# A change to a kernel

A Trainium2 kernel in raw Bass. Each change is traced through the code before it is run; then its result is given, and at the end why.

## The inputs

From the reference program:

~~~python
kernel_name = 'mk_cond_resid_d4_seqx_r8_183e9a'
~~~

The reference program's inputs, by name, type and shape:

~~~text
x: float32 [8, 128, 512]
itok_Bx16_0_63: int32 [8, 16]
itok_B_207_1644: int32 [8]
itok_B_0_4: int32 [8]
itok_B_0_7: int32 [8]
itok_B_2_6: int32 [8]
L0_cond_Wq: float32 [4096, 512]
L0_cond_Wk: float32 [1024, 512]
L0_cond_Wv: float32 [1024, 512]
L0_cond_Wo: float32 [512, 4096]
L0_cond_q_norm_w: float32 [128]
L0_cond_k_norm_w: float32 [128]
L0_cond_k_cache: float32 [64, 32, 8, 128]
L0_cond_v_cache: float32 [64, 32, 8, 128]
L1_cond_weight: float32 [512, 512]
L1_cond_lora_A: float32 [5, 512, 32]
L1_cond_lora_B_w: float32 [512, 32]
L2_cond_W: float32 [512, 512]
L2_cond_Wr: float32 [8, 512]
L2_cond_A: float32 [8, 16, 512]
L2_cond_B: float32 [8, 512, 16]
L3_cond_W_gate: float32 [1376, 512]
L3_cond_W_up: float32 [1376, 512]
L3_cond_W_down: float32 [512, 1376]
L3_cond_A_gate: float32 [1, 16, 16, 512]
L3_cond_B_gate: float32 [1, 16, 1376, 16]
L3_cond_A_up: float32 [1, 16, 16, 512]
L3_cond_B_up: float32 [1, 16, 1376, 16]
L3_cond_A_down: float32 [1, 16, 16, 1376]
L3_cond_B_down: float32 [1, 16, 512, 16]
~~~

## The kernel

This version passes the check below. Parts that the changes do not touch are left out, as marked.

~~~python
from contextlib import ExitStack
import numpy as np
import concourse.bass as bass
from concourse import mybir
F32 = mybir.dt.float32
F32R = mybir.dt.float32r
I32 = mybir.dt.int32
ALU = mybir.AluOpType
ACT = mybir.ActivationFunctionType
P = 128
B, S, HID = 8, 128, 512
D, HQ, HK = 128, 32, 8
REP = HQ // HK
# ... lines 14 to 17 left out
HALF = KEYS // 2
DC = HID // P
NT = HK * B
GW = (REP * DC + 2 * DC + REP * DC) * P
PIECES = 8
PW = GW // PIECES
WKV = REP * DC * P
WWO = WKV + 2 * DC * P
QKV_PIECES = -(-WWO // PW)
# ... lines 27 to 35 left out
BR = B * R3
# ... lines 37 to 39 left out
HB = B // 2
HT = HB * S
FW = (DC + 1) * P * 2 + HID + P
GU, DN = slice(0, 1280), slice(1280, 1920)
# ... lines 44 to 46 left out
def build(nc, t, out):
    ctx = ExitStack()
    with ctx:
        def sb(name, shape, dt=F32, where=ctx):
            return where.enter_context(nc.sbuf_tensor(name, shape, dt))
        def sem(name):
            return ctx.enter_context(nc.semaphore(name))
        ident = sb("ident", [P, P])
        spare = sb("spare", [P, 16])
        acc = sb("acc", [P, B, HID])
        banks = ctx.enter_context(nc.psum_tensor("banks", [P, 8, 512], F32))
        score_ps = [banks[:, 0:2, :], banks[:, 2:4, :]]
        pt_ps = banks[:, 4:6, :].rearrange("p a n -> p (a n)")[:, 0:KEYS]
        q_ps = banks[:, 6, :]
        misc_ps = banks[:, 7, :]
        kt_ps = banks[:, 0:2, :].rearrange("p a n -> p (a n)")[:, 0:KEYS]
# ... lines 63 to 102 left out
        w2_pair = sb("w2_pair", [P, 2, DC, HID], F32R)
        d_b = sb("d_b", [P, HID])
        b1_raw = sb("b1_raw", [P, HID])
        w1_pair = sb("w1_pair", [P, 2, DC, HID], F32R)
        a1_pair = sb("a1_pair", [P, 2, DC, P], F32R)
        gu_b = sb("gu_b", [P, 2, FP])
        d_a = sb("d_a", [P, FT, BR])
# ... lines 110 to 115 stand in the diff
        ra_pair = sb("ra_pair", [P, 2, DC, E + ER], F32R, where=mix)
        b2_raw = sb("b2_raw", [P, HID], where=mix)
        b2_pair = sb("b2_pair", [P, 2, HID], F32R, where=mix)
# ... lines 119 to 122 left out
        x2t_pair = sb("x2t_pair", [P, 2, DC, P], F32R, where=mix)
# ... lines 124 to 130 left out
        lbias = sb("lbias", [P, B, E], where=mix)
# ... lines 132 to 136 left out
        expl = sb("expl", [P, E], where=mix)
        gate = sb("gate", [P, E], where=mix)
        gsum = sb("gsum", [P, 1], where=mix)
# ... lines 140 to 150 stand in the diff
        act_pair = [sb(f"act_pair{i}", [P, 2, HT], F32R) for i in range(2)]
        ffn_bank = [banks[:, j, :] for j in range(HB)]
        t_ps, g_ps, u_ps, tg_ps = (banks[:, j, :] for j in range(4, 8))
        s_const = sem("s_const")
        s_trig = sem("s_trig")
        s_acc0 = sem("s_acc0")
# ... lines 157 to 160 left out
        w_hi, w_lo = sem("w_hi"), sem("w_lo")
# ... lines 162 to 199 left out
        w1_hi, w1_lo, w2_hi, w2_lo = sem("w1_hi"), sem("w1_lo"), sem("w2_hi"), sem("w2_lo")
# ... lines 201 to 203 left out
        lang_done, lbias_done = sem("lang_done"), sem("lbias_done")
# ... lines 205 to 209 left out
        gates = sem("gates")
# ... lines 211 to 215 left out
        x3_done, x3t_done, x3t_hi, x3t_lo = sem("x3_done"), sem("x3t_done"), sem("x3t_hi"), sem("x3t_lo")
        s_gu = [sem(f"s_gu{i}") for i in range(2)]
        s_dn = [sem(f"s_dn{i}") for i in range(2)]
        gu_hi, gu_lo = sem("gu_hi"), sem("gu_lo")
        dn_hi, dn_lo = sem("dn_hi"), sem("dn_lo")
        ga_got, ga_hi, ga_lo = sem("ga_got"), sem("ga_hi"), sem("ga_lo")
        db_hi, db_lo = sem("db_hi"), sem("db_lo")
        tg_done, tg_own, tg_hi, tg_lo = sem("tg_done"), sem("tg_own"), sem("tg_hi"), sem("tg_lo")
        g_done, u_done = sem("g_done"), sem("u_done")
# ... lines 225 to 227 left out
        td_own, td_hi, td_lo = sem("td_own"), sem("td_hi"), sem("td_lo")
        ffn_done, ffn_added = sem("ffn_done"), sem("ffn_added")
        block = ctx.enter_context(nc.Block())
        def product(e, dst, lhs, rhs, first, last):
            e.matmul(dst, lhs(0), rhs(0), start=first, stop=False)
            e.matmul(dst, lhs(0), rhs(1), start=False, stop=False)
            return e.matmul(dst, lhs(1), rhs(0), start=False, stop=last)
        def steps(e, step):
            step(0, 0)
            with e.Fori(0, (NT - PIECES - 2) // 2) as i:
                step(2 * i + 1, 1)
                step(2 * i + 2, 0)
            step(NT - PIECES - 1, 1)
            with e.Fori(0, (PIECES - 2) // 2) as i:
                step(2 * i + NT - PIECES, 0, w=False)
                step(2 * i + NT - PIECES + 1, 1, w=False)
            step(NT - 2, 0, x=False, w=False)
            step(NT - 1, 1, x=False, w=False, nxt=False)
        def tiles(e, half, step):
            odd = (half * FT) % 2
# ... lines 248 to 252 left out
        def settle(e, k):
            e.tensor_tensor(spare[:, k:k + 1], ident[:, 0:1], ident[:, 0:1], ALU.mult)
        @block.sync
        def _(sp):
            def load_x(n, par):
                sp.dma_start(x_raw[:, par, :], t["xT"][ds(n % B), :, :].rearrange("a p n -> p (a n)")).then_inc(s_xin[par], 16)
            def load_w(m, par):
                sp.dma_start(w_raw[:, par, :], t["w_att"][ds(m), :, :].rearrange("a p n -> p (a n)")).then_inc(s_win[par], 16)
            def load_kv(n, par, used=False):
                g, b = n // B, n % B
                _, pages = nc.values_load_multi_w_load_instructions(
                    t["pages"][ds(b), :], engines=[sp.engine], min_val=0, max_val=PAGES - 1,
                    skip_runtime_bounds_check_because="page numbers are below PAGES")
                if used:
                    sp.wait_ge(v_lo, n - 1)
                    sp.wait_ge(kt_done, n - 1)
                for j, page in enumerate(pages):
                    a = PSIZE * (j % 4)
                    sp.dma_start(kv_raw[a:a + PSIZE, par, j // 4, :],
                                 t["kv"][ds(g), ds(page), :, :].rearrange("g a s n -> s (g a n)")).then_inc(s_kvin[par], 16)
            load_x(0, 0)
            load_w(0, 0)
            load_w(1, 1)
# ... lines 276 to 278 left out
            _, lengths = nc.values_load_multi_w_load_instructions(
                t["seqlens"].unsqueeze(0), engines=[sp.engine], min_val=0, max_val=POS_END - 1,
                skip_runtime_bounds_check_because="cache lengths are below POS_END")
            for m in range(2, 4):
                sp.wait_ge(w_lo, m - 1)
                load_w(m, m % 2)
# ... lines 285 to 303 stand in the diff
                    load_w(n + 1 + PIECES, 1 - par)
                if x:
                    sp.wait_ge(x_lo, n + 2)
                    load_x(n + 3, 1 - par)
                load_kv(n + 2, par, True)
            last_w = NT - PIECES - 1
# ... lines 310 to 313 left out
            for n in range(last_w, NT - 2):
                step(n, n % 2, x=n + 3 < NT, w=False)
                if n == NT - PIECES + 1:
                    _, labels = nc.values_load_multi_w_load_instructions(
                        t["label"].unsqueeze(0), engines=[sp.engine], min_val=0, max_val=4,
                        skip_runtime_bounds_check_because="indices of block 1's LoRA are below 5")
                    sp.wait_ge(added, NT - PIECES)
# ... lines 321 to 325 left out
            _, loras = nc.values_load_multi_w_load_instructions(
                t["lora"].unsqueeze(0), engines=[sp.engine], min_val=0, max_val=15,
# ... lines 328 to 335 left out
            sp.dma_start(own_rows[:], t["own"]).then_inc(s_small, 16)
            for b in range(B):
                rows = slice(b * R3, (b + 1) * R3)
                for k in range(2):
                    sp.dma_start(gu_a[:, k, b, :], t["gu_a"][k, ds(loras[b]), :, :].rearrange("a p n -> p (a n)")).then_inc(s_ffs, 16)
                    sp.dma_start(gu_b[rows, k, :], t["gu_b"][k, ds(loras[b]), :, :].rearrange("a r n -> r (a n)")).then_inc(s_ffs, 16)
# ... lines 342 to 348 stand in the diff
                    sp.dma_start(raw[:, lo:hi], t["fw"][src, ds(ft), :, :].rearrange("a p n -> p (a n)")).then_inc(done, 16)
                if not (isinstance(m, int) and m < 2):
                    sp.wait_ge(gu_lo, m - 1)
                load(F_GATE, F_GATE_B, 0, s_gu[par])
                load(F_UP, F_UP_B, 1, s_gu[par])
                sp.dma_start(raw[:, F_GATE_B:F_GATE_B + P], gu_b[:, 0, ds(ft * P, P)]).then_inc(s_gu[par], 16)
                sp.dma_start(raw[:, F_UP_B:F_UP_B + P], gu_b[:, 1, ds(ft * P, P)]).then_inc(s_gu[par], 16)
                if not (isinstance(m, int) and m < 2):
# ... lines 357 to 363 stand in the diff
                tiles(sp, half, lambda ft, par: load_fw(half * FT + ft, ft, par))
            for b in range(B):
                sp.wait_ge(ffn_added, b + 1)
                sp.dma_start(out[b], acc[:, b, :]).then_inc(stored, 16)
            sp.wait_ge(stored, 16 * B)
        @block.gpsimd
        def _(pool):
# ... lines 371 to 374 left out
            def w_low(m, par):
                at = (m % (2 * PIECES)) * PW
                pool.wait_ge(w_hi, m + 1)
                pool.tensor_tensor(w_pair[:, 1, ds(at, PW)], w_raw[:, par, :],
                                   w_pair[:, 0, ds(at, PW)].bitcast(F32), ALU.subtract).then_inc(w_lo, 1)
# ... lines 380 to 397 left out
                h = D // 2
                pool.tensor_tensor(q_cos[:, :, 0:h], q_cos[:, :, 0:h], q_sin[:, :, h:D], ALU.add)
                pool.tensor_tensor(q_cos[:, :, h:D], q_cos[:, :, h:D], q_sin[:, :, 0:h], ALU.add).then_inc(q_rot, 1)
# ... lines 401 to 417 stand in the diff
                    q_norm(n + 1, 1 - par)
                if x:
                    x_low(n + 2, par)
                if w:
                    w_low(n + PIECES, par)
            steps(pool, step)
            pool.wait_ge(added, NT - PIECES)
# ... lines 425 to 432 left out
            def fw_low(m, par, cols, hi_sem, lo_sem):
                pool.wait_ge(hi_sem, m + 1)
                pool.tensor_tensor(fw_pair[par][:, 1, cols], fw_raw[par][:, cols], fw_pair[par][:, 0, cols].bitcast(F32),
                                   ALU.subtract).then_inc(lo_sem, 1)
            def ff_step(m, par):
                fw_low(m, par, GU, gu_hi, gu_lo)
                fw_low(m - 1, 1 - par, DN, dn_hi, dn_lo)
            fw_low(0, 0, GU, gu_hi, gu_lo)
            for half in range(2):
                if half:
                    ff_step(FT, FT % 2)
                tiles(pool, half, lambda ft, par: ff_step(half * FT + ft, par))
            fw_low(2 * FT - 1, 1, DN, dn_hi, dn_lo)
        @block.scalar
        def _(act):
            def copy_q(n):
                act.wait_ge(q_done, n + 1)
                if not (isinstance(n, int) and n == 0):
                    act.wait_ge(q_mul, 2 * n)
                act.activation(q_sb[:].rearrange("p h d -> p (h d)"), q_ps, ACT.Copy).then_inc(q_copied, 1)
            def square_q(n):
                act.wait_ge(q_copied, n + 1)
                for h in range(REP):
                    last = act.activation(q_ps[:, h * D:(h + 1) * D], q_sb[:, h, :], ACT.Square, accum_out=q_ss[:, h:h + 1])
                last.then_inc(q_sq, 1)
            def copy_kv(n, par):
                act.wait_ge(kvp_done, n + 1)
                if not (isinstance(n, int) and n < 2):
                    act.wait_ge(v_lo, n - 1)
                    act.wait_ge(kt_done, n - 1)
                act.activation(kv_raw[:, par, KC - 1, :], misc_ps[:, 0:2 * D], ACT.Copy).then_inc(kv_copied, 1)
                act.wait_ge(kv_copied, n + 1)
                act.activation(squares[:], kv_raw[:, par, KC - 1, 0:D], ACT.Square, accum_out=k_ss[:]).then_inc(k_sq, 1)
            def x_high(n, par):
                act.wait_ge(s_xin[par], 16 * (n // 2 + 1))
                if not (isinstance(n, int) and n < 2):
                    act.wait_ge(kvp_done, n - 1)
                act.activation(x_pair[par][:, 0], x_raw[:, par, :].rearrange("p (c n) -> p c n", c=DC),
                               ACT.Copy).then_inc(x_hi, 1)
            def v_high(n, par):
                act.wait_ge(s_kvin[par], 16 * NPP * (n // 2 + 1))
                if not (isinstance(n, int) and n < 2):
                    act.wait_ge(pv_done, n - 1)
                act.activation(v_pair[par][:, 0], kv_raw[:, par, :, D:2 * D], ACT.Copy).then_inc(v_hi, 1)
            def qt_high(n):
                act.wait_ge(qt_done, n + 1)
                act.activation(qt_pair[:, 0].rearrange("p h n -> p (h n)"), q_ps, ACT.Copy).then_inc(qt_hi, 1)
            def kt_high(n):
                act.wait_ge(kt_done, n + 1)
                act.activation(kt_pair[:, 0], kt_ps, ACT.Copy).then_inc(kt_hi, 1)
            def o_high(n):
                act.wait_ge(pv_done, n + 1)
                act.activation(o_pair[:, 0].rearrange("p h n -> p (h n)"), misc_ps, ACT.Copy).then_inc(o_hi, 1)
            def pt_high(n, h):
                act.wait_ge(t_done, REP * n + h + 1)
                act.activation(pt_pair[:, 0, h].rearrange("p c n -> p (c n)"), pt_ps, ACT.Copy).then_inc(pt_hi, 1)
# ... lines 489 to 493 left out
            def step(n, par, x=True, w=True, nxt=True):
                first = isinstance(n, int) and n == 0
# ... lines 496 to 498 left out
                if not first:
# ... lines 500 to 504 left out
                if nxt:
                    copy_q(n + 1)
                pt_high(n, 1)
                if nxt:
# ... lines 509 to 512 left out
                if nxt:
# ... lines 514 to 525 left out
            act.activation(w1_pair[:, 0].rearrange("p c n -> p (c n)"), w1_raw[:], ACT.Copy).then_inc(w1_hi, 1)
            o_high(NT - 1)
            def to_high(dst, src, done, count, hi_sem, scale=1.0):
                act.wait_ge(done, count)
                act.activation(dst, src, ACT.Copy, scale=scale).then_inc(hi_sem, 1)
            def x1t_high(b):
                to_high(x1t_pair[:, 0].rearrange("p c n -> p (c n)"), banks[:, 0, :], x1t_done, b + 1, x1t_hi)
            def x2t_high(b):
                to_high(x2t_pair[:, 0].rearrange("p c n -> p (c n)"), banks[:, 3, :], x2t_done, b + 1, x2t_hi)
            def low_high(b):
                to_high(low_pair[:, 0], banks[0:R1, 1, 0:P], low_done, b + 1, low_hi, LORA1_SCALE)
            def keep(x_sb, b, done, kept):
                to_high(acc[:, ds(b), :].rearrange("p b n -> p (b n)"), x_sb[:], done, b + 1, kept)
            def stage(b, nxt=True, after=True):
                act.wait_ge(gates, GSTEPS * b + 2)
                act.activation(expl[:], logits[:], ACT.Exp).then_inc(exp_done, 1)
                if nxt:
                    low_high(b + 1)
                    keep(x2_sb, b + 1, x2_done, x2_kept)
# ... lines 545 to 550 stand in the diff
                to_high(x3t_pair[:, 0, :, ds(b * S, S)], banks[:, 7, :].rearrange("p (c n) -> p c n", c=DC),
                        x3t_done, b + 1, x3t_hi)
            x1t_high(0)
            to_high(b1_pair[:, 0], b1_raw[0:R1], s_b1, 16, b1_hi)
            low_high(0)
            act.wait_ge(s_small, 16 * 6)
            act.activation(ra_pair[:, 0], ra_raw[:], ACT.Copy)
            act.activation(b2_pair[:, 0], b2_raw[:], ACT.Copy).then_inc(sm_hi, 1)
            to_high(w2_pair[:, 0].rearrange("p c n -> p (c n)"), w2_raw[:], s_w2, 16, w2_hi)
# ... lines 560 to 579 stand in the diff
                    act.wait_ge(down_done, m - 1)
                act.activation(fw_pair[par][:, 0, DN], fw_raw[par][:, DN], ACT.Copy).then_inc(dn_hi, 1)
            def swish(m, par):
# ... lines 583 to 596 stand in the diff
            lora_high(tg_pair[0], tg_own, 3, tg_hi)
            lora_high(td_pair, td_own, 1, td_hi)
            lora_high(tg_pair[1], tg_own, 4, tg_hi)
# ... lines 600 to 602 left out
            lora_high(td_pair, td_own, 2, td_hi)
        @block.vector
        def _(dve):
            def q_rope(n, k):
                if k == 0:
                    dve.wait_ge(q_copied, n + 1)
                    if not (isinstance(n, int) and n == 0):
                        dve.wait_ge(qt_done, n)
                dve.tensor_tensor((q_cos, q_sin)[k][:], q_sb[:], tabs[:, ds(n % B), k, :].broadcast_to([P, REP, D]),
                                  ALU.mult).then_inc(q_mul, 1)
            def k_rope(n, par):
                dve.wait_ge(k_rsd, n + 1)
                for k, dst in enumerate((k_cos, k_sin)):
                    dve.scalar_tensor_tensor(out=dst[:], in0=kv_raw[:, par, KC - 1, 0:D], scalar=k_rs[:, 0:1],
                                             in1=tabs[:, ds(n % B), 2 + k, :].rearrange("p a d -> p (a d)"),
                                             op0=ALU.mult, op1=ALU.mult).then_inc(k_mul, 1)
# ... lines 619 to 623 left out
            def low(hi_sem, count, pair, src, lo_sem):
                dve.wait_ge(hi_sem, count)
                dve.tensor_tensor(pair[1], src, pair[0].bitcast(F32), ALU.subtract).then_inc(lo_sem, 1)
            def qt_low(n):
                low(qt_hi, n + 1, [qt_pair[:, k].rearrange("p h n -> p (h n)") for k in range(2)], q_ps, qt_lo)
            def kt_low(n):
                low(kt_hi, n + 1, [kt_pair[:, k] for k in range(2)], kt_ps, kt_lo)
            def o_low(n):
                low(o_hi, n + 1, [o_pair[:, k].rearrange("p h n -> p (h n)") for k in range(2)], misc_ps, o_lo)
            def pt_low(n, h):
                low(pt_hi, REP * n + h + 1, [pt_pair[:, k, h].rearrange("p c n -> p (c n)") for k in range(2)],
                    pt_ps, pt_lo)
            def mask_max(n, par, h):
# ... lines 637 to 639 left out
                if not (isinstance(n, int) and n == 0):
# ... lines 641 to 649 left out
                dve.tensor_scalar(nbias[:, h:h + 1], smax[:, h:h + 1], q_rs[par][:, h:h + 1], -1.0,
                                  ALU.mult, ALU.mult).then_inc(biased, 1)
            def normalise(n, h):
# ... lines 653 to 655 left out
                dve.tensor_scalar(prob[:, h, :], prob[:, h, :], rsum[:, h:h + 1], None,
                                  ALU.mult).then_inc(normed, 1)
            def make_mask(n, par):
                if not (isinstance(n, int) and n < 2):
                    dve.wait_ge(masked, REP * (n - 1))
                dve.tensor_scalar(mask[:, par, 0:CACHE], iota[:], seq_f[:, ds(n % B)], NEG, ALU.is_ge,
                                  ALU.mult).then_inc(mask_done, 1)
            def w_high(m, par):
                dve.wait_ge(s_win[par], 16 * (m // 2 + 1))
                if not (isinstance(m, int) and m < PIECES):
                    dve.wait_ge(kvp_done, m - PIECES + 1)
                dve.tensor_scalar(w_pair[:, 0, ds((m % (2 * PIECES)) * PW, PW)], w_raw[:, par, :], 1.0, None,
                                  ALU.mult).then_inc(w_hi, 1)
            def add_attention(n):
# ... lines 670 to 676 stand in the diff
            cos, sin = trig[:, :, 0:h], trig[:, :, h:D]
            for k in range(2):
                scale = 1.0 if k == 0 else float(D) ** 0.5
                for j, (src, sign, tab) in enumerate(((cos, 1, 0), (cos, 1, 0), (sin, 1, 1), (sin, -1, 1))):
                    half = slice(h * (j % 2), h * (j % 2) + h)
                    last = dve.scalar_tensor_tensor(
# ... lines 683 to 689 stand in the diff
            dve.wait_ge(halves, 1)
            make_mask(0, 0)
            dve.wait_ge(tab_done, 1)
            q_rope(0, 0)
            q_rope(0, 1)
# ... lines 695 to 708 stand in the diff
                    o_low(n - 1)
                mask_max(n, par, 2)
                pt_low(n, 0)
                normalise(n, 2)
                if w:
                    w_high(n + PIECES, par)
                if nxt:
                    q_rope(n + 1, 0)
                pt_low(n, 1)
                if nxt:
                    q_rope(n + 1, 1)
                mask_max(n, par, 3)
                if nxt:
# ... lines 722 to 724 left out
                if nxt:
                    qt_low(n + 1)
                    kt_low(n + 1)
                if not first:
                    add_attention(n - 1)
                pt_low(n, 3)
                if first:
                    dve.wait_ge(s_acc0, 16)
# ... lines 733 to 735 left out
            low(w1_hi, 1, [flat(w1_pair[:, k]) for k in range(2)], w1_raw[:], w1_lo)
            o_low(NT - 1)
            add_attention(NT - 1)
            def begin_a(b):
                if isinstance(b, int) and b == 0:
# ... lines 741 to 745 left out
                dve.tensor_scalar(a1_pair[:, 0, :, 0:R1], a1_raw[:, ds(b), :, :].rearrange("p b c r -> p (b c) r"),
                                  1.0, None, ALU.mult).then_inc(a1_hi, 1)
                dve.tensor_scalar(x1_sb[:], acc[:, ds(b), :].rearrange("p b n -> p (b n)"), 1.0, None,
                                  ALU.mult).then_inc(x1_done, 1)
            def x1t_low(b):
                low(x1t_hi, b + 1, [flat(x1t_pair[:, k]) for k in range(2)], banks[:, 0, :], x1t_lo)
            def lora1_low(b):
                dve.wait_ge(low_hi, b + 1)
                dve.scalar_tensor_tensor(out=low_pair[:, 1], in0=banks[0:R1, 1, 0:P], scalar=LORA1_SCALE,
                                         in1=low_pair[:, 0].bitcast(F32), op0=ALU.mult,
                                         op1=ALU.subtract).then_inc(low_lo, 1)
            def end_a(b):
                dve.wait_ge(y1_done, b + 1)
                if not (isinstance(b, int) and b == 0):
                    dve.wait_ge(x2_kept, b)
                dve.tensor_tensor(x2_sb[:], banks[:, 2, :], x1_sb[:], ALU.add).then_inc(x2_done, 1)
            def gate_start(b):
                n = GSTEPS * b
                dve.wait_ge(hl_done, b + 1)
                dve.tensor_tensor(logits[:], banks[:, 4, 0:E], lbias[:, ds(b), :].rearrange("p b e -> p (b e)"),
# ... lines 766 to 770 left out
            def gate_end(b):
                n = GSTEPS * b
                every = logits[:].unsqueeze(1).broadcast_to([P, E, E])
                own = logits[:].unsqueeze(2).broadcast_to([P, E, E])
                dve.wait_ge(gates, n + 2)
                dve.tensor_tensor(above[:], every, own, ALU.is_gt)
                dve.tensor_tensor(equal[:], every, own, ALU.is_equal).then_inc(gates, 1)
                dve.wait_ge(gates, n + 3)
                dve.tensor_tensor(equal[:], equal[:], lower[:], ALU.mult).then_inc(gates, 1)
# ... lines 780 to 785 left out
                dve.scalar_tensor_tensor(out=gate[:], in0=rank[:], scalar=1.5, in1=expl[:], op0=ALU.is_lt,
                                         op1=ALU.mult).then_inc(gates, 1)
# ... lines 788 to 792 left out
                dve.tensor_scalar(gate[:], gate[:], grec[:], LORA2_SCALE, ALU.mult, ALU.mult).then_inc(gates, 1)
                dve.wait_ge(gates, n + 10)
                dve.tensor_tensor(hg[:], banks[:, 4, E:E + ER].rearrange("p (e r) -> p e r", e=E),
                                  gate[:].unsqueeze(2).broadcast_to([P, E, R2]), ALU.mult).then_inc(gates, 1)
            def end_b(b):
                dve.wait_ge(y2_done, b + 1)
                dve.wait_ge(x2_kept, b + 1)
                if not (isinstance(b, int) and b == 0):
                    dve.wait_ge(x3_kept, b)
                dve.tensor_tensor(x3_sb[:], banks[:, 6, :], acc[:, ds(b), :].rearrange("p b n -> p (b n)"),
                                  ALU.add).then_inc(x3_done, 1)
            def x2t_low(b):
                low(x2t_hi, b + 1, [flat(x2t_pair[:, k]) for k in range(2)], banks[:, 3, :], x2t_lo)
            def stage(b, nxt=True, after=True):
                gate_start(b)
                gate_end(b)
                if nxt:
# ... lines 810 to 815 stand in the diff
                    x2t_low(b + 1)
                end_b(b)
                if after:
# ... lines 819 to 824 stand in the diff
            lora1_low(0)
            dve.wait_ge(sm_hi, 1)
            dve.tensor_tensor(ra_pair[:, 1], ra_raw[:], ra_pair[:, 0].bitcast(F32), ALU.subtract)
# ... lines 828 to 833 left out
            dve.wait_ge(lang_done, 1)
            for b in range(B):
                last = dve.tensor_scalar(lbias[:, b, :], experts[:], lang_f[:, b:b + 1], LANG_BIAS,
                                         ALU.is_equal, ALU.mult)
            last.then_inc(lbias_done, 1)
# ... lines 839 to 859 stand in the diff
                dve.wait_ge(gsig_done, m + 1)
                dve.wait_ge(u_done, m + 1)
                if not (isinstance(m, int) and m == 0):
# ... lines 863 to 874 stand in the diff
                own(t_ps, half).then_inc(td_own, 1)
                low(td_hi, half + 1, [td_pair[:, j] for j in range(2)], own_f.rearrange("p b n -> p (b n)"), td_lo)
            def add_ffn(half):
# ... lines 878 to 890 stand in the diff
            down_lora(1, (tg_lo, 4))
            add_ffn(1)
        @block.tensor
        def _(pe):
            def group_at(n):
                return ((n // B) % 2) * GW
            def project_q(n, par, part):
                if part == 0:
                    pe.wait_ge(x_lo, n + 1)
                    pe.wait_ge(w_lo, (n // B) * PIECES + QKV_PIECES)
                    if not (isinstance(n, int) and n == 0):
                        pe.wait_ge(qt_lo, n)
                at = group_at(n)
                for c in range(2 * part, 2 * part + 2):
                    last = product(pe, q_ps, lambda k: x_pair[par][:, k, c, :],
                                   lambda k: w_pair[:, k, ds(at + c * REP * P, REP * P)], c == 0, c == DC - 1)
                if part == 1:
                    last.then_inc(q_done, 1)
            def project_kv(n, par):
                if isinstance(n, int) and n == 1:
                    pe.wait_ge(kv_copied, 1)
                elif not (isinstance(n, int) and n == 0):
                    pe.wait_ge(o_lo, n - 1)
                at = group_at(n) + WKV
                for c in range(DC):
                    last = product(pe, misc_ps[:, 0:2 * D], lambda k: x_pair[par][:, k, c, :],
                                   lambda k: w_pair[:, k, ds(at + c * 2 * D, 2 * D)], c == 0, c == DC - 1)
                last.then_inc(kvp_done, 1)
            def transpose_q(n):
                pe.wait_ge(q_rot, n + 1)
                pe.wait_ge(q_sq, n + 1)
                for h in range(REP):
                    last = pe.transpose(q_ps[:, h * P:(h + 1) * P], q_cos[:, h, :], ident[:])
                last.then_inc(qt_done, 1)
            def transpose_cached_k(n, par):
                pe.wait_ge(s_kvin[par], 16 * NPP * (n // 2 + 1))
                if not (isinstance(n, int) and n == 0):
# ... lines 928 to 933 left out
            def scores(n, h):
# ... lines 935 to 937 left out
                elif h > 1:
                    pe.wait_ge(masked, REP * n + h - 1)
                elif not (isinstance(n, int) and n == 0):
                    pe.wait_ge(masked, REP * n)
                for a in range(2):
                    last = product(pe, score_ps[h % 2][:, a, 0:HALF], lambda k: qt_pair[:, k, h, :],
                                   lambda k: kt_pair[:, k, a * HALF:(a + 1) * HALF], True, True)
                last.then_inc(scored, 1)
            def transpose_p(n, h):
                pe.wait_ge(normed, REP * n + h + 1)
                if not (isinstance(n, int) and n == 0 and h == 0):
                    pe.wait_ge(pt_lo, REP * n + h)
                for c in range(KC):
                    last = pe.transpose(pt_ps[:, c * P:(c + 1) * P], prob[:, h, c * P:(c + 1) * P], ident[:])
                last.then_inc(t_done, 1)
            def values(n, par):
                pe.wait_ge(pt_lo, REP * (n + 1))
                pe.wait_ge(v_lo, n + 1)
                for c in range(KC):
                    last = product(pe, misc_ps.rearrange("p (h n) -> p h n", h=REP),
                                   lambda k: v_pair[par][:, k, c, :], lambda k: pt_pair[:, k, :, c, :],
                                   c == 0, c == KC - 1)
                last.then_inc(pv_done, 1)
            def project_out(n, part, steady=True):
                if part == 0:
# ... lines 963 to 965 left out
                    pe.wait_ge(w_lo, (n // B) * PIECES + PIECES)
                at = group_at(n) + WWO
                for h in range(2 * part, 2 * part + 2):
                    last = product(pe, misc_ps, lambda k: o_pair[:, k, h, :],
                                   lambda k: w_pair[:, k, ds(at + h * HID, HID)], h == 0, h == REP - 1)
                if part == 1:
                    last.then_inc(wo_done, 1)
            def step(n, par, x=True, w=True, nxt=True):
                first = isinstance(n, int) and n == 0
                scores(n, 0)
                scores(n, 1)
                if not first:
# ... lines 978 to 980 left out
                if nxt:
# ... lines 982 to 984 left out
                if nxt:
# ... lines 986 to 988 left out
                if not first:
                    project_out(n - 1, 0, nxt)
                if nxt:
# ... lines 992 to 994 left out
                if not first:
# ... lines 996 to 1008 left out
            def transpose4(bank, src):
                for c in range(DC):
                    last = pe.transpose(bank[:, c * P:(c + 1) * P], src[:, c * P:(c + 1) * P], ident[:])
                return last
            def linear(dst, xt, w, stop):
                for c in range(DC):
                    last = product(pe, dst, lambda k: xt[:, k, c, :], lambda k: w[:, k, c, :], c == 0,
                                   stop and c == DC - 1)
                return last
            def x1_transpose(b):
                pe.wait_ge(x1_done, b + 1)
                transpose4(banks[:, 0, :], x1_sb).then_inc(x1t_done, 1)
            def lora1(b):
                pe.wait_ge(x1t_lo, b + 1)
                pe.wait_ge(a1_lo, b + 1)
                for c in range(DC):
                    last = product(pe, banks[:, 1, 0:P], lambda k: a1_pair[:, k, c, :], lambda k: x1t_pair[:, k, c, :],
                                   c == 0, c == DC - 1)
                last.then_inc(low_done, 1)
            def block1(b):
                linear(banks[:, 2, :], x1t_pair, w1_pair, False)
                pe.wait_ge(low_lo, b + 1)
                product(pe, banks[:, 2, :], lambda k: low_pair[:, k, :], lambda k: b1_pair[:, k, :],
                        False, True).then_inc(y1_done, 1)
# ... lines 1033 to 1049 stand in the diff
                if after:
                    x1_transpose(b + 2)
                pe.wait_ge(x3_done, b + 1)
                transpose4(banks[:, 7, :], x3_sb).then_inc(x3t_done, 1)
            x1_transpose(0)
            lora1(0)
            pe.wait_ge(w1_lo, 1)
            pe.wait_ge(b1_lo, 1)
            block1(0)
# ... lines 1059 to 1081 stand in the diff
                                                             (1, u_ps, F_UP, F_UP_B, act_done, u_done)):
                    if not (isinstance(m, int) and m == 0):
                        pe.wait_ge(sem_read, m)
                    for c in range(DC):
                        product(pe, dst, lambda j: fw_pair[par][:, j, at + c * P:at + (c + 1) * P],
                                lambda j: x3t_pair[:, j, c, tokens(half)], c == 0, False)
                    if isinstance(m, int) and m == half * FT:
                        pe.wait_ge(tg_lo, 2 * half + k + 1)
                    product(pe, dst, lambda j: fw_pair[par][:, j, at_b:at_b + P], lambda j: tg_pair[k][:, j, :],
                            False, True).then_inc(sem_done, 1)
# ... lines 1092 to 1097 stand in the diff
                for j in range(HB):
                    product(pe, ffn_bank[j], lambda k: act_pair[par][:, k, j * S:(j + 1) * S],
                            lambda k: fw_pair[par][:, k, F_DOWN:F_DOWN_A], start, False)
                product(pe, t_ps, lambda k: fw_pair[par][:, k, F_DOWN_A:FW], lambda k: act_pair[par][:, k, :],
                        start, stop).then_inc(down_done, 1)
            def down_lora(half):
                pe.wait_ge(td_lo, half + 1)
                for j in range(HB):
                    product(pe, ffn_bank[j], lambda k: td_pair[:, k, j * S:(j + 1) * S], lambda k: db_pair[:, k, :],
                            False, True).then_inc(ffn_done, 1)
            def ff_tiles(half):
                def ff_step(ft, par):
# ... lines 1110 to 1117 stand in the diff
            down(FT - 1, (FT - 1) % 2, stop=True)
            gate_up_lora(1, 1)
            gate_up(1, FT, FT % 2)
            pe.wait_ge(db_lo, 1)
# ... lines 1122 to 1125 left out
def rope_rows():
    inv = (1.0 / 10000.0 ** (np.arange(0, D, 2, dtype=np.float64) / D)).astype(np.float32)
    pos = np.arange(POS_END - 1 + S, dtype=np.float32)
    angle = (pos[:, None] * inv[None, :]).astype(np.float64)
    return np.concatenate([np.cos(angle), np.sin(angle)], 1).astype(np.float32)
def kernel(**inputs):
# ... lines 1132 to 1142 left out
    w_att = np.concatenate([wq, wkv, wo], 2).reshape(HK, P, PIECES, PW).transpose(0, 2, 1, 3).reshape(NT, P, PW)
    kv = np.stack([i["L0_cond_k_cache"], i["L0_cond_v_cache"]], 3)
    kv = kv.transpose(2, 0, 1, 3, 4).reshape(HK, PAGES, PSIZE, 2 * D)
    arrays = {
        "x": x,
        "xT": x.reshape(B, S, DC, P).transpose(0, 3, 2, 1).reshape(B, P, DC * S),
# ... lines 1149 to 1166 left out
    arrays.update({
# ... lines 1168 to 1175 left out
        "own": np.kron(np.eye(B), np.full((R3, 1), LORA3_SCALE)).astype(np.float32),
# ... lines 1177 to 1191 left out
~~~

## The check

Each version is built for the chip and then run in the instruction-level simulator with its race detector on. The run must end, and the outputs must be finite and agree with the reference within bounds. A version can fail by a data race, a semaphore race, a deadlock, NaN or inf, wrong values, a read of memory that it has not written, or a refusal by the build. The simulator fills memory that was never written with NaN and refuses most reads of bytes that still belong to an earlier tile.

## Change 1, to the kernel above

~~~diff
--- before.py
+++ after.py
@@ -110,6 +110,10 @@
         gu_a = sb("gu_a", [P, 2, B, DC * R3])
         x3t_pair = sb("x3t_pair", [P, 2, DC, B * S], F32R)
         own_rows = sb("own_rows", [P, B])
+        ga_f = sb("ga_f", [P, 2, DC, BR])
+        ga_pair = [sb(f"ga_pair{i}", [P, 2, DC, BR], F32R) for i in range(2)]
+        tg_pair = [sb(f"tg_pair{i}", [P, 2, HT], F32R) for i in range(2)]
+        fw_pair0 = sb("fw_pair0", [P, 2, FW], F32R)
         mix = ExitStack()
         b1_pair = sb("b1_pair", [R1, 2, HID], F32R, where=mix)
         ra_raw = sb("ra_raw", [P, DC, E + ER], where=mix)
@@ -140,11 +144,8 @@
         grec = sb("grec", [P, 1], where=mix)
         mix.close()
         fw_raw = [w2_raw[:, 0:FW], sb("fw_raw1", [P, FW])]
-        fw_pair = [sb(f"fw_pair{i}", [P, 2, FW], F32R) for i in range(2)]
-        ga_f = sb("ga_f", [P, 2, DC, BR])
-        ga_pair = [sb(f"ga_pair{i}", [P, 2, DC, BR], F32R) for i in range(2)]
+        fw_pair = [fw_pair0, sb("fw_pair1", [P, 2, FW], F32R)]
         db_pair = sb("db_pair", [P, 2, HID], F32R)
-        tg_pair = [sb(f"tg_pair{i}", [P, 2, HT], F32R) for i in range(2)]
         td_pair = sb("td_pair", [P, 2, HT], F32R)
         own_f, sig, gsig, act_f = (w1_raw[:, j * HT:(j + 1) * HT] for j in range(4))
         own_f = own_f.rearrange("p (b n) -> p b n", b=HB)
@@ -285,19 +286,19 @@
             for b in range(B):
                 sp.dma_start(trig[:, b, :], t["trig"][ds(lengths[b], S), :]).then_inc(s_trig, 16)
             sp.dma_start(wnorm, t["wnorm"].partition_broadcast(P)).then_inc(s_trig, 16)
-            sp.wait_ge(w_lo, 3)
-            load_w(4, 0)
-            load_kv(0, 0)
-            load_x(1, 1)
-            load_kv(1, 1)
-            for m in range(5, PIECES):
+            for m in range(4, PIECES):
                 sp.wait_ge(w_lo, m - 1)
                 load_w(m, m % 2)
-            sp.dma_start(acc[:], t["x"].rearrange("b s n -> s b n")).then_inc(s_acc0, 16)
+                if m == 5:
+                    load_kv(0, 0)
+                    load_x(1, 1)
+                if m == 6:
+                    load_kv(1, 1)
             sp.wait_ge(x_lo, 1)
             load_x(2, 0)
             sp.wait_ge(w_lo, PIECES - 1)
             load_w(PIECES, 0)
+            sp.dma_start(acc[:], t["x"].rearrange("b s n -> s b n")).then_inc(s_acc0, 16)
             def step(n, par, x=True, w=True):
                 if w:
                     sp.wait_ge(w_lo, n + PIECES)
@@ -342,7 +343,6 @@
                 sp.dma_start(d_a[:, :, rows], t["d_a"][ds(loras[b]), :, :, :].rearrange("a p f r -> p (a f) r")).then_inc(s_ffs, 16)
                 sp.dma_start(d_b[rows, :], t["d_b"][ds(loras[b]), :, :].rearrange("a r n -> r (a n)")).then_inc(s_ffs, 16)
             sp.wait_ge(s_ffs, 16 * 6 * B)
-            sp.wait_ge(x3_done, B)
             def load_fw(m, ft, par):
                 raw = fw_raw[par]
                 def load(lo, hi, src, done):
@@ -357,7 +357,9 @@
                     sp.wait_ge(dn_lo, m - 1)
                 load(F_DOWN, F_DOWN_A, 2, s_dn[par])
                 sp.dma_start(raw[:, F_DOWN_A:FW], d_a[:, ds(ft), :].rearrange("p f n -> p (f n)")).then_inc(s_dn[par], 16)
+            sp.wait_ge(w2_lo, 1)
             load_fw(0, 0, 0)
+            sp.wait_ge(x3t_lo, B)
             for half in range(2):
                 if half:
                     load_fw(FT, 0, FT % 2)
@@ -401,17 +403,18 @@
             pool.memset(mask[:, :, CACHE:KEYS], 0.0)
             pool.memset(half_neg[:], -0.5).then_inc(halves, 1)
             x_low(0, 0)
-            for m in range(QKV_PIECES):
+            for m in range(QKV_PIECES + 1):
                 w_low(m, m % 2)
             pool.wait_ge(halves, 1)
             k_norm(0)
             q_rotate(0)
             q_norm(0, 0)
             x_low(1, 1)
-            for m in range(QKV_PIECES, PIECES):
-                w_low(m, m % 2)
+            w_low(PIECES - 2, 0)
             def step(n, par, x=True, w=True, nxt=True):
                 v_low(n, par)
+                if isinstance(n, int) and n == 0:
+                    w_low(PIECES - 1, 1)
                 if nxt:
                     k_norm(n + 1)
                     q_rotate(n + 1)
@@ -545,6 +548,8 @@
                 to_high(hgt_pair[:, 0], banks[:, 5, 0:P], hgt_done, b + 1, hgt_hi)
                 if nxt:
                     x2t_high(b + 1)
+                else:
+                    lora_high(tg_pair[0], tg_own, 1, tg_hi)
                 if after:
                     x1t_high(b + 2)
                 keep(x3_sb, b, x3_done, x3_kept)
@@ -560,20 +565,23 @@
             keep(x2_sb, 0, x2_done, x2_kept)
             x2t_high(0)
             x1t_high(1)
+            def lora_high(pair, done, n, hi_sem):
+                to_high(pair[:, 0], own_f.rearrange("p b n -> p (b n)"), done, n, hi_sem)
+            def gu_high(m, par):
+                act.wait_ge(s_gu[par], 16 * 4 * (m // 2 + 1))
+                if not (isinstance(m, int) and m < 2):
+                    act.wait_ge(u_done, m - 1)
+                act.activation(fw_pair[par][:, 0, GU], fw_raw[par][:, GU], ACT.Copy).then_inc(gu_hi, 1)
             with act.Fori(0, B - 2) as b:
                 stage(b)
+            for k in range(2):
+                to_high(ga_pair[k][:, 0], ga_f[:, k], ga_got, k + 1, ga_hi)
+            gu_high(0, 0)
             stage(B - 2, after=False)
             stage(B - 1, nxt=False, after=False)
             act.wait_ge(x3t_lo, B)
             act.wait_ge(s_ffs, 16 * 6 * B)
             act.activation(db_pair[:, 0], d_b[:], ACT.Copy).then_inc(db_hi, 1)
-            for k in range(2):
-                to_high(ga_pair[k][:, 0], ga_f[:, k], ga_got, k + 1, ga_hi)
-            def gu_high(m, par):
-                act.wait_ge(s_gu[par], 16 * 4 * (m // 2 + 1))
-                if not (isinstance(m, int) and m < 2):
-                    act.wait_ge(u_done, m - 1)
-                act.activation(fw_pair[par][:, 0, GU], fw_raw[par][:, GU], ACT.Copy).then_inc(gu_hi, 1)
             def dn_high(m, par):
                 act.wait_ge(s_dn[par], 16 * 2 * (m // 2 + 1))
                 if not (isinstance(m, int) and m < 2):
@@ -583,14 +591,10 @@
                 act.wait_ge(g_done, m + 1)
                 act.activation(sig, g_ps, ACT.Sigmoid).then_inc(sig_done, 1)
                 to_high(act_pair[par][:, 0], act_f, act_done, m + 1, act_hi)
-            def lora_high(pair, done, n, hi_sem):
-                to_high(pair[:, 0], own_f.rearrange("p b n -> p (b n)"), done, n, hi_sem)
             def ff_step(m, par):
                 gu_high(m, par)
                 dn_high(m - 1, 1 - par)
                 swish(m - 1, 1 - par)
-            gu_high(0, 0)
-            lora_high(tg_pair[0], tg_own, 1, tg_hi)
             lora_high(tg_pair[1], tg_own, 2, tg_hi)
             tiles(act, 0, ff_step)
             ff_step(FT, FT % 2)
@@ -670,7 +674,7 @@
                 dve.wait_ge(wo_done, n + 1)
                 dst = acc[:, ds(n % B), :].rearrange("p a n -> p (a n)")
                 dve.tensor_tensor(dst, misc_ps, dst, ALU.add).then_inc(added, 1)
-            for m in range(4):
+            for m in range(QKV_PIECES):
                 w_high(m, m % 2)
             dve.wait_ge(s_trig, 16 * (B + 1))
             h = D // 2
@@ -683,7 +687,7 @@
                         out=tabs[:, :, 2 * k + tab, half], in0=src, scalar=sign * scale,
                         in1=wnorm[:, k, half].unsqueeze(1).broadcast_to([P, B, h]), op0=ALU.mult, op1=ALU.mult)
             last.then_inc(tab_done, 1)
-            w_high(4, 0)
+            w_high(QKV_PIECES, QKV_PIECES % 2)
             dve.wait_ge(s_const, 48)
             dve.tensor_copy(seq_f[:], seq_i[:]).then_inc(seq_done, 1)
             dve.wait_ge(seq_done, 1)
@@ -695,14 +699,15 @@
             k_rope(0, 0)
             qt_low(0)
             kt_low(0)
-            for m in range(5, PIECES):
-                w_high(m, m % 2)
+            w_high(PIECES - 2, 0)
             def step(n, par, x=True, w=True, nxt=True):
                 first = isinstance(n, int) and n == 0
                 mask_max(n, par, 0)
                 mask_max(n, par, 1)
                 normalise(n, 0)
                 normalise(n, 1)
+                if first:
+                    w_high(PIECES - 1, 1)
                 if nxt:
                     make_mask(n + 1, 1 - par)
                 if not first:
@@ -810,6 +815,8 @@
                     lora1_low(b + 1)
                     end_a(b + 1)
                 low(hgt_hi, b + 1, [hgt_pair[:, k] for k in range(2)], banks[:, 5, 0:P], hgt_lo)
+                if not nxt:
+                    gate_up_lora(0, banks[:, 0, :])
                 if after:
                     begin_a(b + 2)
                 if nxt:
@@ -819,6 +826,16 @@
                     x1t_low(b + 2)
                 low(x3t_hi, b + 1, [x3t_pair[:, k, :, ds(b * S, S)] for k in range(2)],
                     banks[:, 7, :].rearrange("p (c n) -> p c n", c=DC), x3t_lo)
+            def own(src, half):
+                return dve.tensor_tensor(own_f, src.rearrange("p (b n) -> p b n", b=HB),
+                                         own_rows[:, half * HB:(half + 1) * HB].unsqueeze(2).broadcast_to([P, HB, S]),
+                                         ALU.mult)
+            def gate_up_lora(n, bank=tg_ps, used=None):
+                dve.wait_ge(tg_done, n + 1)
+                if used:
+                    dve.wait_ge(*used)
+                own(bank, n // 2).then_inc(tg_own, 1)
+                low(tg_hi, n + 1, [tg_pair[n % 2][:, j] for j in range(2)], own_f.rearrange("p b n -> p (b n)"), tg_lo)
             begin_a(0)
             x1t_low(0)
             low(b1_hi, 1, [b1_pair[:, k] for k in range(2)], b1_raw[0:R1], b1_lo)
@@ -839,21 +856,16 @@
             low(w2_hi, 1, [flat(w2_pair[:, k]) for k in range(2)], w2_raw[:], w2_lo)
             with dve.Fori(0, B - 2) as b:
                 stage(b)
-            stage(B - 2, after=False)
-            stage(B - 1, nxt=False, after=False)
             dve.wait_ge(s_ffs, 16 * 6 * B)
             for k in range(2):
                 for c in range(DC):
                     last = dve.tensor_copy(ga_f[:, k, c].rearrange("p (b r) -> p b r", b=B),
                                            gu_a[:, k, :, c * R3:(c + 1) * R3])
                 last.then_inc(ga_got, 1)
-            low(db_hi, 1, [db_pair[:, k] for k in range(2)], d_b[:], db_lo)
             for k in range(2):
                 low(ga_hi, k + 1, [ga_pair[k][:, j] for j in range(2)], ga_f[:, k], ga_lo)
-            def own(src, half):
-                return dve.tensor_tensor(own_f, src.rearrange("p (b n) -> p b n", b=HB),
-                                         own_rows[:, half * HB:(half + 1) * HB].unsqueeze(2).broadcast_to([P, HB, S]),
-                                         ALU.mult)
+            stage(B - 2, after=False)
+            stage(B - 1, nxt=False, after=False)
             def gated(m, par):
                 dve.wait_ge(sig_done, m + 1)
                 dve.tensor_tensor(gsig, g_ps, sig, ALU.mult).then_inc(gsig_done, 1)
@@ -863,12 +875,6 @@
                     dve.wait_ge(act_lo, m)
                 dve.tensor_tensor(act_f, u_ps, gsig, ALU.mult).then_inc(act_done, 1)
                 low(act_hi, m + 1, [act_pair[par][:, k] for k in range(2)], act_f, act_lo)
-            def gate_up_lora(n, used=None):
-                dve.wait_ge(tg_done, n + 1)
-                if used:
-                    dve.wait_ge(*used)
-                own(tg_ps, n // 2).then_inc(tg_own, 1)
-                low(tg_hi, n + 1, [tg_pair[n % 2][:, j] for j in range(2)], own_f.rearrange("p b n -> p (b n)"), tg_lo)
             def down_lora(half, used):
                 dve.wait_ge(down_done, (half + 1) * FT)
                 dve.wait_ge(*used)
@@ -878,13 +884,13 @@
                 for b in range(half * HB, (half + 1) * HB):
                     dve.wait_ge(ffn_done, b + 1)
                     dve.tensor_tensor(acc[:, b, :], ffn_bank[b % HB], acc[:, b, :], ALU.add).then_inc(ffn_added, 1)
-            gate_up_lora(0)
-            gate_up_lora(1, (tg_lo, 1))
+            gate_up_lora(1, banks[:, 1, :], (tg_lo, 1))
+            low(db_hi, 1, [db_pair[:, k] for k in range(2)], d_b[:], db_lo)
             gated(0, 0)
             tiles(dve, 0, gated)
-            gate_up_lora(2, (tg_lo, 2))
+            gate_up_lora(2, used=(tg_lo, 2))
             down_lora(0, (tg_lo, 3))
-            gate_up_lora(3, (td_lo, 1))
+            gate_up_lora(3, used=(td_lo, 1))
             gated(FT, FT % 2)
             add_ffn(0)
             tiles(dve, 1, lambda ft, par: gated(FT + ft, par))
@@ -1033,17 +1039,37 @@
             def x2_transpose(b):
                 pe.wait_ge(x2_done, b + 1)
                 transpose4(banks[:, 3, :], x2_sb).then_inc(x2t_done, 1)
+            def tokens(half):
+                return slice(half * HT, (half + 1) * HT)
+            def gate_up_lora(half, k, bank=tg_ps):
+                if half == 0:
+                    pe.wait_ge(ga_lo, k + 1)
+                    pe.wait_ge(x3t_lo, HB)
+                elif k == 0:
+                    pe.wait_ge(x3t_lo, B)
+                else:
+                    pe.wait_ge(tg_own, 2 * half + k)
+                for c in range(DC):
+                    last = product(pe, bank, lambda j: ga_pair[k][:, j, c, :], lambda j: x3t_pair[:, j, c, tokens(half)],
+                                   c == 0, c == DC - 1)
+                last.then_inc(tg_done, 1)
             def stage(b, nxt=True, after=True):
                 pe.wait_ge(x2t_lo, b + 1)
                 linear(banks[:, 4, 0:E + ER], x2t_pair, ra_pair, True).then_inc(hl_done, 1)
                 if nxt:
                     lora1(b + 1)
                     block1(b + 1)
+                else:
+                    linear(banks[:, 6, :], x2t_pair, w2_pair, False)
+                    gate_up_lora(0, 0, banks[:, 0, :])
                 pe.wait_ge(gates, GSTEPS * b + GSTEPS)
                 pe.transpose(banks[:, 5, 0:P], hg[:].rearrange("p e r -> p (e r)"), ident[:]).then_inc(hgt_done, 1)
-                linear(banks[:, 6, :], x2t_pair, w2_pair, False)
-                if nxt:
+                if nxt:
+                    pe.wait_ge(w2_lo, 1)
+                    linear(banks[:, 6, :], x2t_pair, w2_pair, False)
                     x2_transpose(b + 1)
+                else:
+                    gate_up_lora(0, 1, banks[:, 1, :])
                 pe.wait_ge(hgt_lo, b + 1)
                 product(pe, banks[:, 6, :], lambda k: hgt_pair[:, k, :], lambda k: b2_pair[:, k, :],
                         False, True).then_inc(y2_done, 1)
@@ -1059,23 +1085,10 @@
             x2_transpose(0)
             x1_transpose(1)
             pe.wait_ge(sm_lo, 1)
-            pe.wait_ge(w2_lo, 1)
             with pe.Fori(0, B - 2) as b:
                 stage(b)
             stage(B - 2, after=False)
             stage(B - 1, nxt=False, after=False)
-            pe.wait_ge(x3t_lo, B)
-            def tokens(half):
-                return slice(half * HT, (half + 1) * HT)
-            def gate_up_lora(half, k):
-                if half == 0:
-                    pe.wait_ge(ga_lo, k + 1)
-                if half or k:
-                    pe.wait_ge(tg_own, 2 * half + k)
-                for c in range(DC):
-                    last = product(pe, tg_ps, lambda j: ga_pair[k][:, j, c, :], lambda j: x3t_pair[:, j, c, tokens(half)],
-                                   c == 0, c == DC - 1)
-                last.then_inc(tg_done, 1)
             def gate_up(half, m, par):
                 pe.wait_ge(gu_lo, m + 1)
                 for k, dst, at, at_b, sem_read, sem_done in ((0, g_ps, F_GATE, F_GATE_B, gsig_done, g_done),
@@ -1092,6 +1105,8 @@
             def down(m, par, start=False, stop=False):
                 pe.wait_ge(dn_lo, m + 1)
                 pe.wait_ge(act_lo, m + 1)
+                if isinstance(m, int) and m == 0:
+                    pe.wait_ge(tg_own, 2)
                 if isinstance(m, int) and m == FT:
                     pe.wait_ge(ffn_added, HB)
                     pe.wait_ge(td_own, 1)
@@ -1110,8 +1125,6 @@
                     gate_up(half, half * FT + ft, par)
                     down(half * FT + ft - 1, 1 - par, start=isinstance(ft, int) and ft == 1)
                 tiles(pe, half, ff_step)
-            gate_up_lora(0, 0)
-            gate_up_lora(0, 1)
             gate_up(0, 0, 0)
             ff_tiles(0)
             gate_up_lora(1, 0)
~~~

### Trace

1. The diff, in its order.
- Allocation: `ga_f`, `ga_pair`, `tg_pair` and `fw_pair0` move ahead of `mix`.
- SP: startup loads interleave differently, and the `acc` load moves after `load_w(PIECES, 0)`. `load_fw(0, 0, 0)` is gated by `w2_lo` instead of `x3_done`, and `x3t_lo >= B` follows it.
- Pool: six `w_low`, then pieces 6 and 7 later.
- ACT: `ga_pair` highs and `gu_high(0, 0)` come before stage B-2. `lora_high` for `tg_pair[0]` enters the last stage.
- DVE: five `w_high`, then 5, 6 and 7 spread out. The `ga_f` work precedes stage B-2, and `gate_up_lora(0, banks[:, 0, :])` enters the last stage.
- PE: two LoRA products go to banks 0 and 1 inside the last stage. The `w2_lo` wait moves into `stage`, and `down(0)` gains `tg_own >= 2`.

2. Startup counts. The arrays give REP=4 and DC=4, so GW=40*128=5120, PW=640, WWO=3072 and QKV_PIECES=5. DVE produces pieces 0..4, the tables, 5, then (after `kt_low(0)`) 6, and 7 inside step 0. Pool lowers 0..5, then 6, then 7 in step 0. Every piece from 0 to 7 appears once on each side, in order.

3. Can SP and the pieces deadlock? `load_w(4)` waits `w_lo` 3, `load_w(5)` 4, `load_w(6)` 5 and `load_w(7)` 6. Pool reaches `w_lo` 6 before `k_norm(0)`, needing `w_hi` 6. DVE gives that after `s_trig`, whose loads were issued earlier. PE's `project_q(0)` needs `w_lo` 5, which does not depend on piece 6. DVE reaches `w_high(6)` after `kt_low(0)`, which needs cached K. `load_kv(0, 0)` is issued at m=5, after only `w_lo` 4, so no cycle forms.

4. Is piece 7 produced in time? `w_high(7)` follows `normalise(0, 1)`, which needs scores 0 and 1 of step 0, and those need piece 5 at most. `load_w(7)` needs `w_lo` 6, already met. Pool's `w_low(7)` follows `v_low(0)`, whose pages are already requested. SP then passes `w_lo >= 7` from piece 6 and issues `load_w(8, 0)`; the first step waits for 8. The first `project_out` waits `w_lo` 8 in step 1, after both halves exist.

5. Are `w_raw` slots safe? Piece m replaces m-2, whose lowering is `w_lo` m-1, the number waited for. For m=8 that is 7, as written. Each `s_win` has one transfer outstanding, so `16*(m//2+1)` cannot be filled by the next one. The Trainium skill's DMA bandwidth and descriptors page warns about two flights sharing a semaphore; this wait sequence excludes it.

6. `acc` load. It still increments `s_acc0` once. DVE waits for it at the end of step 0, before the first `add_attention`. SP reaches it after `x_lo` 1 and `w_lo` 7, neither of which depends on that DVE wait.

7. Can the early `load_fw(0)` overwrite live data? `fw_raw[0]` is `w2_raw[:, 0:FW]`. ACT reads `w2_raw` before `w2_hi`; DVE waits for `w2_hi`, reads it and gives `w2_lo`. SP waits `w2_lo` 1, so both readers are finished. Its SBUF sources `gu_b` and `d_a` completed through `s_ffs >= 16*6*B`. `fw_raw1` still overlays `mix`, and its first load follows `x3t_lo` B. That follows the last x3 transpose, which follows x3 and the final y2 product.

8. Do early writes hit `mix`? `fw_pair0`, `ga_f`, `ga_pair` and `tg_pair` are now outside it. `fw_pair1`, `db_pair`, `td_pair` and `act_pair` remain after it. ACT writes `db_pair` only after `x3t_lo` B, and `gu_high(1, 1)` comes later still. The growth during `mix` is 4096+8192+8192+15360 = 35840 bytes. The full SBUF total is unavailable because allocation lines are left out. The post-`mix` set itself does not grow. Whether shifted `mix` buffers meet a late attention read also rests on omitted lines.

9. ACT and DVE before stage B-2. DVE waits for `s_ffs`, fills `ga_f`, gives `ga_got` 1 and 2, then waits `ga_hi` 1 and 2. ACT finishes the same stages 0..5, waits `ga_got` and gives `ga_hi`. Its `gu_high(0, 0)` needs `s_gu[0] >= 64`: two weight loads and two row loads, all issued after `w2_lo`. SP does not wait for x3 before issuing them.

10. Last stage, b=7. PE computes the gate linear, bank 6, then bank 0. Bank 0 last held x1t for b=7; `lora1(7)` waited `x1t_lo` 8, after ACT and DVE reads. Bank 1 held the low product; `block1(7)` waited `low_lo` 8. Bank 6's y2 for b=6 was read before `x3_done` 7, which PE waited for at the end of stage 6. The LoRA inputs need `ga_lo` 1 and 2 and `x3t_lo` 4, all supplied earlier by DVE.

11. Does that stage cycle? DVE finishes the gates, PE transposes `hg`, ACT gives `hgt_hi`, and DVE gives `hgt_lo` before waiting `tg_done` 1. PE issued that product before waiting for gates. DVE gives `tg_own` 1; ACT follows `hgt_hi` with `lora_high`, giving `tg_hi` 1. DVE then gives `tg_lo` 1 and runs `end_b`. PE needs only `hgt_lo` for y2, so the chain advances through x3 and `x3t_lo` 8.

12. Is `own_f` overwritten too soon? The second LoRA call waits `tg_done` 2 and `tg_lo` 1. The latter follows ACT's read and DVE's own low read. DVE gives `tg_own` 2 before requiring `tg_hi` 2. ACT reaches that after the `db_pair` high, which depends on nothing later on DVE.

13. FFN banks. `gate_up` uses banks 5 and 6: `hgt_lo` 8 closes bank 5, and `x3_done` 8 closes bank 6. `down(0)` starts banks 0..3. Its added `pe.wait_ge(tg_own, 2)` closes DVE reads of banks 0 and 1. Banks 2 and 3 were released by `x2_done` 8 and `x2t_lo` 8. The next LoRA uses bank 7 after `x3t_lo` 8; its second product waits `tg_own` 3. This also meets the bank rule of the Trainium skill's PSUM page.

14. Accumulation and names. In the last stage the open bank-6 group is interrupted only by groups in banks 0, 1 and 5, while a first-matmul clear covers its own bank. PE's w2 read still follows `w2_lo` 1, reached in stage 0. Helpers defined below DVE and ACT `stage` are bound before the `nxt=False` call.

15. The riskiest new access is `down(0)` overwriting banks 0 and 1 while DVE may still evacuate the early LoRA products; `tg_own >= 2` closes it. Early `fw_raw[0]` reuse is closed by `w2_lo`. Omitted layout leaves some risk, but the printed lines show no fault, so the forecast is a pass.

Verdict before the run: it passes the check (chance of passing: 77 in 100).

### Result

The version failed with a data race.

~~~text
RaceCondition: Single-core race (core 0)
READ(lbias) without proper synchronization with prior op WRITE(lbias) which is DVE instruction #2584, but this READ is only synchronized with DVE instructions through #2583.
Prior Instruction I-4488 : DVE TensorScalarPtr wait:S[lang_done]>=1 out=[dt.float32@lbias_set:[[64, 128], [1, 8]]] in=[dt.float32@experts_set:[[8, 128], [1, 8]], dt.float32@lang_f_set:[[8, 128], [1, 1]], 5] op0=AluOpType.is_equal reverse0=False op1=AluOpType.mult reverse1=False apply_transpose=False is_tensor_scalar_addr=False is_scalar_tensor_tensor=False is_tensor_tensor_scan=False negate_second_output=False 
Current Instruction I-4506 : DVE TensorTensor out=[dt.float32@logits_set:[[8, 128], [1, 8]]] in=[dt.float32@banks_set+2048:[[4096, 128], [1, 8]], dt.float32@lbias_set:R[DVE_tmp_4511][[64, 128], [1, 8]]] op=AluOpType.add  update:S[gates]++1
~~~

## Trying a fix

I-4488, DVE #2584, waits for `lang_done` and writes offset 0 of `lbias`: the first of the eight writes. I-4506 is the add in `gate_start`, reading `lbias` at a register offset; even with its wait for `hl_done`, it is synchronized with DVE only through #2583. Formerly PE waited for `w2_lo` 1 before its stage loop. DVE gives that count after the `lbias` writes, so the first `hl_done` covered them by way of PE. The change moved this wait inside `stage`, behind the linear that gives `hl_done`, and the cover was lost. Program order on DVE does not replace it. DVE must wait for its own writes: `lbias_done` 1, given by the last of them. One wait before the loop serves all eight stages and leaves the later `w2_lo` wait on PE alone.

~~~diff
--- before.py
+++ after.py
@@ -855,4 +855,5 @@
             last.then_inc(lbias_done, 1)
             low(w2_hi, 1, [flat(w2_pair[:, k]) for k in range(2)], w2_raw[:], w2_lo)
+            dve.wait_ge(lbias_done, 1)
             with dve.Fori(0, B - 2) as b:
                 stage(b)
~~~

The new wait follows the writes and the `w2` lowering, so every `gate_start` read comes after all eight `lbias` writes. The writes need `lang_done`, which DVE already awaits, so no cycle forms, and neither a count nor space changes. What remains is a fault that this one hid in the later stages: the early LoRA products in banks 0 and 1, or a buffer moved across `mix`. The printed waits cover these, so a pass is likelier. Chance of passing: 80 in 100.

The patched version passed the check.

The pass confirms that waiting for `lbias_done` removes the reported race and that no second fault stops the check; the patched version was not run on a chip. The forecast's "The printed waits cover these" went too far for the buffers moved across `mix`: whether they meet a late attention read rests on left-out lines, and only the pass speaks for them. The patch cures the fault with real order. No part of the change is given up. The same wait inside `gate_start`, directly before the read, would also serve.

## Why change 1 failed

The deciding rule is on the Trainium skill's VectorE page: issue order on DVE does not make a same-engine read after write safe. Without `w2_lo`, PE's early waits, such as `sm_lo` and `x2t_lo`, reach back only to DVE work before the `lbias` writes. The lines that give the first of these counts are left out, but the message ends the cover at #2583.

On a chip (not run), seven more `lbias` writes and the `w2` low lie between the named pair. The same page measured that one intervening DVE op removes the staleness, so likely only the checker objects. That is a measurement, not a guarantee.

The trace in hindsight. Step 14 stopped short. Its sentence "PE's w2 read still follows `w2_lo` 1, reached in stage 0" is true, but it tested the moved wait only for the buffer in its name. It assumed that the wait protected nothing else. Step 1 had listed the move, but no step visited `lbias`.

The printed code was enough to show the loss: following `hl_done` 1 backwards would have found no DVE increment issued after the `lbias` writes.

Step 15 then called `down(0)` the riskiest access and said that "the printed lines show no fault", which was false. Its `tg_own` wait is sound as traced, but it was not the access that lost a guard.

To carry over. When a semaphore wait is dropped or moves later past other instructions, trace everything the waited increment proved complete, including the producer engine's own later reads, not only the buffer the semaphore is named for.
